# A change to a kernel

A Trainium2 kernel in raw Bass. Each change is traced through the code before it is run; then its result is given, and at the end why.

## The inputs

From the reference program:

~~~python
kernel_name = 'mk_seq_preln_d1_jaxref_r4_d8db09'
~~~

The reference program's inputs, by name, type and shape:

~~~text
L0_attn_x: float32 [8, 1024, 512]
L0_attn_W_to_kv: float32 [128, 512]
L0_attn_W_compress: float32 [64, 128]
L0_attn_ln_gamma: float32 [64]
L0_attn_ln_beta: float32 [64]
L0_attn_W_q_comp: float32 [64, 64]
L0_attn_W_kv_comp: float32 [128, 64]
L0_attn_W_comp2lat: float32 [128, 64]
L0_attn_W_out_res: float32 [512, 128]
L0_attn_b_out_res: float32 [512]
L0_ffn_W1: float32 [2048, 512]
L0_ffn_W2: float32 [512, 2048]
L0_ffn_W3: float32 [2048, 512]
~~~

## The kernel

This version passes the check below. Parts that the changes do not touch are left out, as marked.

~~~python
from collections import namedtuple
from contextlib import ExitStack
import numpy as np
import concourse.bass as bass
from concourse import mybir
F32 = mybir.dt.float32
F32R = mybir.dt.float32r
F16 = mybir.dt.float16
BF16 = mybir.dt.bfloat16
I32 = mybir.dt.int32
ALU = mybir.AluOpType
ACT = mybir.ActivationFunctionType
# ... lines 13 to 15 left out
NH = 16
NK = NS * NH
EPS = 1e-5
WTK, WCT, WQ, WK, WV, WCL, WOR, GB, BIAS, NSM = 0, 512, 576, 640, 704, 832, 896, 1408, 1410, 1922
# ... lines 20 to 36 left out
def one(a):
    return a + 1
def tile_no(a, t):
    return 4 * a + t + 1
# ... lines 41 to 64 left out
    def wait_ge(self, sem, value):
        if self.known.get(sem, 0) < value:
            self.engine.wait_ge(sem, value)
            self.known[sem] = value
class Steps:
    def __init__(self, waits, sem):
        self.waits, self.sem, self.n = waits, sem, 0
# ... lines 72 to 77 left out
def build_kernel(nc, x, xT, w13, w13t, w2, small, cst, tab, wscr, w2scr, w2tmp, out):
    with ExitStack() as ctx:
# ... lines 80 to 97 left out
        Q = sb("Q", [128, 512], F32R)
        Kh = sb("Kh", [128, 1024], F32R)
        Kl = sb("Kl", [128, 1024], F32R)
        V = sb("V", [128, 8, 128], F16)
        xraw = sb("xraw", [128, 2, 512], F32)
        XL2 = sb("XL2", [128, 512], F32R)
        PB = sb("PB", [128, 1024], F32)
        Ph = sb("Ph", [128, 1024], F16)
        Pl = sb("Pl", [128, 1024], F16)
        PT = sb("PT", [128, 2, 1024], F16)
# ... lines 108 to 111 left out
        Mh = sb("Mh", [128, 512], F32R)
        Ml = sb("Ml", [128, 512], F32R)
        bb = sb("bb", [128, 512], F32)
        Wc = sb("Wc", [128, 4, 128], F32R)
        Wph = sb("Wph", [128, 2, 128], F32R)
        Wpl = sb("Wpl", [128, 2, 128], F32R)
        cs = sb("cst_s", [128, NCST], F32)
        id16 = sb("id16", [128, 128], F16)
# ... lines 120 to 124 left out
        PF = ctx.enter_context(nc.psum_tensor("PF", [128, 4, 512], F32))
        PD = ctx.enter_context(nc.psum_tensor("PD", [128, 2, 512], F32))
        X, Y = XY[:, 0:512], XY[:, 512:1024]
# ... lines 128 to 134 stand in the diff
        flat = ring[:, :, :].rearrange("p a b -> p (a b)")
        R, wsm = flat[:, 4096:6144], flat[:, 6144:8192]
# ... lines 137 to 143 stand in the diff
        w2s = W2S[:, :, :, :, :].rearrange("p a b c d -> p (a b c d)")
        PB2 = half[:, 0:2048].bitcast(F32)
        Ph2, Pl2 = half[:, 2048:3072], half[:, 3072:4096]
# ... lines 147 to 165 left out
        def col1(a, t, i):
            c = (64, 192)[a] + 4 * t + i
            return st[:, c:c + 1]
# ... lines 169 to 174 stand in the diff
            return tile_no(a, k) - 4 * PLAIN
        def latent_ready(a):
            return (a_c0, one(a)) if a < PLAIN else (v_c0, one(a) - PLAIN)
        def banks(a):
            return (PF[:, 0, :], PF[:, 1, :]) if a == 0 else (X, Y)
        had, idn, ones = cs[:, HAD:HAD + 128], cs[:, IDN:IDN + 128], cs[:, ONE:ONE + 1]
        idd, msk = cs[:, IDD:IDD + 64], cs[:, MSK:MSK + 128]
        gam, bet = wsm[:, GB:GB + 1], wsm[:, GB + 1:GB + 2]
# ... lines 183 to 197 left out
        def xparts(a, k):
            if a % 2 and k % 2:
                return Q[:, :], XL2[:, :]
# ... lines 201 to 207 left out
            r = home(a, t)
            return ring[:, r, :] if r < 16 else WX[:, t * 512:(t + 1) * 512]
        def xquarter(s, half, k):
# ... lines 211 to 216 stand in the diff
            if s == 0:
                return XF[:, m, i, :].rearrange("p (t f c) -> p f t c", t=4, f=2)
            return staging(i, m).rearrange("p (t c) -> p t c", t=4)
        def staging(i, m):
            return ((Ph[:, :], Pl[:, :]), (PT[:, 0, :], PT[:, 1, :]),
                    tuple(PB[:, h * 512:(h + 1) * 512].bitcast(F16) for h in range(2)))[i % 3][m]
# ... lines 223 to 231 left out
        d_n = [sem(f"d_n{h}") for h in range(7)]
# ... lines 233 to 237 left out
        p_cp, p_ct, p_vt, p_pj = sem("p_cp"), sem("p_ct"), sem("p_vt"), sem("p_pj")
        p_sc, p_tr, p_pv, p_op, p_xt = sem("p_sc"), sem("p_tr"), sem("p_pv"), sem("p_op"), sem("p_xt")
        p_fm, p_wb, p_g2 = sem("p_fm"), sem("p_wb"), sem("p_g2")
        p_gu, p_d = sem("p_gu"), sem("p_d")
        a_xh, a_wc, a_wf, a_id, a_cT, a_c0, a_wph = (sem(f"a_{s}") for s in ("xh", "wc", "wf", "id", "cT", "c0", "wph"))
        a_nm, a_VT, a_kh, a_k2, a_k3, a_qh, a_m = (sem(f"a_{s}") for s in ("nm", "VT", "kh", "k2", "k3", "qh", "m"))
        a_ex, a_ph, a_PT, a_ol, a_xn = sem("a_ex"), sem("a_ph"), sem("a_PT"), sem("a_ol"), sem("a_xn")
        a_fe, a_sq, a_w2, a_sc, a_wh, a_xf = (sem(f"a_{s}") for s in ("fe", "sq", "w2", "sc", "wh", "xf"))
        a_cb, a_p5, a_sb, a_sc2, a_hi = (sem(f"a_{s}") for s in ("cb", "p5", "silB", "silC", "hi"))
        v_step = sem("v_step")
        v_cc, v_xl, v_wc, v_wf, v_pb, v_wg, v_wp = (sem(f"v_{s}") for s in ("cc", "xl", "wc", "wf", "pb", "wg", "wpl"))
        v_c0 = sem("v_c0")
        v_V, v_rk, v_yk, v_rq, v_xq, v_K, v_Q = (sem(f"v_{s}") for s in ("V", "rk", "yk", "rq", "xq", "K", "Q"))
        v_bn, v_ka, v_kg, v_bb, v_M = (sem(f"v_{s}") for s in ("bn", "ka", "kg", "bb", "M"))
# ... lines 252 to 259 left out
        def _(sp):
            w = Waits(sp)
            def load_x(a):
                if tenant(a):
                    w.wait_ge(d_out[home(a, 0) // 4], 64 * tenant(a))
                elif a == 4:
                    w.wait_ge(a_wh, 2 * NH)
# ... lines 267 to 276 stand in the diff
                    sp.dma_start(xrow(a, t), x[(a * 4 + t) * 128:(a * 4 + t + 1) * 128, :]).then_inc(d_x[home(a, t)], 16)
            def load_xT(a, k):
                if a >= 4:
# ... lines 280 to 282 left out
                elif a == 3:
                    w.wait_ge(v_xf, 7)
                elif a == 2 and k < 2:
                    w.wait_ge(p_cp, tile_no(0, 1))
                elif a == 2 and k == 3:
# ... lines 288 to 296 stand in the diff
                w.wait_ge(a_fe, 4 * q + 4)
                sp.dma_start(w2tmp.rearrange("(p b) d -> p (b d)", b=16)[:, q * 2048:(q + 1) * 2048], W2R[q]).then_inc(d_tmp, 16)
            def load_had16():
                w.wait_ge(p_fm, NH)
                sp.dma_start(had, cst[:, NCST:NCST + 128]).then_inc(d_had, 16)
            def load_half(i):
# ... lines 303 to 307 left out
                sp.dma_start(W2R[i % 2].rearrange("p (v d) -> p v d", v=4), rows128[:, v:v + 4, :]).then_inc(d_w2v[i % 2], 16)
            def load_raw(h):
                if h:
                    w.wait_ge(g_wm, 2 * h)
                sp.dma_start(RAW[:, :, :].rearrange("p f c -> p (f c)"), w13t[:, h, :]).then_inc(d_raw, 16)
            def store_forms(h):
                w.wait_ge(a_wh, 2 * h + 2)
                w.wait_ge(v_wl, 2 * h + 2)
                sp.dma_start(wscr[h], WS[:, h % 2].rearrange("p a b c -> p (a b c)")).then_inc(d_wst[h % 2], 16)
            def load_forms(k):
# ... lines 318 to 321 left out
                sp.dma_start(WS[:, h % 2].rearrange("p a b c -> p (a b c)"), wscr[h]).then_inc(d_wld[h % 2], 16)
            def store_w2(i):
                q = (2, 3, 0, 1)[i]
                w.wait_ge(v_w2, 4 * i + 4)
                sp.dma_start(w2scr[q], W2S[:, q % 2].rearrange("p a b c -> p (a b c)")).then_inc(d_w2st[q % 2], 16)
            def load_w2s(q):
                w.wait_ge(d_w2st[q % 2], 32)
                w.wait_ge(p_d, d_no(q - 2, 7))
                sp.dma_start(W2S[:, q % 2].rearrange("p a b c -> p (a b c)"), w2scr[q % 4]).then_inc(d_w2ld[q % 2], 16)
            def store(s, t):
                a = 2 * s + t // 4
                w.wait_ge(v_ev, d_no(4 * s + 3, t))
                sp.dma_start(out[(s * 8 + t) * 128:(s * 8 + t + 1) * 128, :], xrow(a, t % 4)).then_inc(d_out[home(a, 0) // 4], 16)
            def transposes(a, t, h):
# ... lines 336 to 338 left out
                sp.dma_start_transpose(PT[:, h, 0:n].rearrange("p (s c) -> p s c", c=128), (Ph, Pl)[h][:, 0:n]).then_inc(d_PT, 16)
            def load_form(s, i):
                w.wait_ge(p_gu, gu_no(NH * s - 1, i))
                w.wait_ge(a_xf, xf_no(s, i))
                for m in range(2):
                    if m:
                        w.wait_ge(v_xf, xf_no(s, i))
                    sp.dma_start_transpose(XF[:, m, i, :].rearrange("p (b c) -> p b c", c=128), staging(i, m)).then_inc(d_XF[i % 3], 16)
# ... lines 347 to 359 left out
            sp.dma_start(wsm[:, 0:NSM], small).then_inc(d_small, 16)
            for k in range(4):
                load_xT(0, k)
            sp.dma_start(cs[:, :], cst[:, 0:NCST]).then_inc(d_cst, 16)
# ... lines 364 to 366 left out
            sp.dma_start(tabs[:, :], tab).then_inc(d_tab, 16)
# ... lines 368 to 443 left out
        def _(pe):
            w = Waits(pe)
            xfree = yfree = None
            def cproj(a, k):
# ... lines 448 to 455 left out
                pe.matmul(b, Wc[:, k, :], l, start=False, stop=k == 3).then_inc(p_cp, 1)
                xfree = (a_cT, one(a))
            def latent(a):
                nonlocal yfree
                _, b = banks(a)
                xTc = work(a)[2]
                n = 64 if a < PLAIN else 128
                w.wait_ge(a_cT, one(a))
                w.wait_ge(d_cst, 16)
                if a > 1:
                    w.wait_ge(*yfree)
                for t in range(4):
                    m = pe.transpose(b[:, t * 128:t * 128 + n], xTc[0:n, t * 128:(t + 1) * 128], idn[0:n, 0:n])
                m.then_inc(p_ct, 1)
                yfree = latent_ready(a)
            def values(a):
                nonlocal xfree
                b = banks(a)[0].bitcast(F16)
                w.wait_ge(v_V, one(a))
                w.wait_ge(a_id, 1)
                w.wait_ge(a_cT, one(a))
                for t in range(4):
                    m = pe.transpose(b[:, t * 128:(t + 1) * 128], V[:, 4 * (a % 2) + t, :], id16[:, :])
                m.then_inc(p_vt, 1)
            def proj(a):
                nonlocal xfree, yfree
                b0, b1 = banks(a)
                w.wait_ge(a_VT, one(a))
                w.wait_ge(v_wp, 1)
# ... lines 485 to 492 stand in the diff
                nonlocal xfree, yfree
                ns = 4 * (a % 2) + t + 1
                W = max(256, ns * 128)
                w.wait_ge(v_Q, one(a))
                w.wait_ge(a_k2, one(a))
                w.wait_ge(a_k3, one(a))
# ... lines 499 to 501 left out
                q = Q[:, t * 128:(t + 1) * 128]
# ... lines 503 to 507 left out
                m.then_inc(p_sc, 1)
# ... lines 509 to 522 left out
            def outp(a, t):
# ... lines 524 to 528 left out
                pe.matmul(Y, ol[:, :], Ml[:, :], start=False, stop=True).then_inc(p_op, 1)
# ... lines 530 to 551 left out
            def cproj1(a, k):
                nonlocal xfree
                b, _ = banks(a)
                w.wait_ge(*xT_loaded(a, k))
                w.wait_ge(a_wf, 1 if a < 2 else 2)
                if k == 0 and a == 1:
                    w.wait_ge(v_pb, 1)
                elif k == 0 and a:
                    w.wait_ge(*xfree)
                pe.matmul(b[0:64, :], (WcF if a < 2 else WcF2)[:, k, :], xsrc(a, k), start=k == 0, stop=k == 3).then_inc(p_cp, 1)
                xfree = (a_cT, one(a))
            def scores1(a, t):
                f, W = own(a, t), max(256, (4 * a + t + 1) * 128)
                q = Q[:, t * 128:(t + 1) * 128]
                w.wait_ge(v_Q, one(a))
                w.wait_ge(a_k2, one(a))
                w.wait_ge(a_k3, one(a))
# ... lines 569 to 574 left out
                m.then_inc(p_sc, 1)
            def trans1(a, t, g):
                f, n = own(a, t), min(4 * a + t + 1, 4 * g + 4) - 4 * g
                w.wait_ge(v_pl, group_no(a, t, g))
                w.wait_ge(a_ex, tile_no(a, t))
                if g:
                    w.wait_ge(a_PT, group_no(a, t, 0))
                for h in range(2):
                    for s in range(n):
                        i = pe.transpose(f.T.bitcast(F16)[:, (h * n + s) * 128:(h * n + s + 1) * 128],
                                         (f.high, f.low)[h][:, (4 * g + s) * 128:(4 * g + s + 1) * 128], id16[:, :])
                i.then_inc(p_tr, 1)
            def pv1(a, t, g):
                f, ns = own(a, t), 4 * a + t + 1
                n = min(ns, 4 * g + 4) - 4 * g
                w.wait_ge(a_PT, group_no(a, t, g))
                for s in range(n):
                    for h in range(2):
                        i = pe.matmul(f.O, V[:, 4 * g + s, :], f.PT[g][:, (h * n + s) * 128:(h * n + s + 1) * 128],
                                      start=4 * g + s == 0 and h == 0, stop=4 * g + s == ns - 1 and h == 1)
                i.then_inc(p_pv, 1)
            def outp1(a, t):
                f = own(a, t)
                w.wait_ge(v_o, tile_no(a, t))
                w.wait_ge(a_ol, tile_no(a, t))
                w.wait_ge(v_M, 1)
                w.wait_ge(a_m, 4)
                pe.matmul(f.P, f.oh[:, :], Mh[:, :], start=True, stop=False)
                pe.matmul(f.P, f.ol[:, :], Ml[:, :], start=False, stop=True).then_inc(p_op, 1)
            def xtrans1(a, t):
                nonlocal xfree, yfree
                n = tile_no(a, t)
                b, f = ((G, U), (X, Y))[a][t % 2], (xs, xs2)[t % 2]
                w.wait_ge(v_xs, n)
                if t >= 2:
                    w.wait_ge(a_xn, n - 2)
                for j in range(4):
                    i = pe.transpose(b[:, j * 128:(j + 1) * 128], f[:, j * 128:(j + 1) * 128], idn)
                i.then_inc(p_xt, 1)
                xfree = yfree = (a_xn, 8)
            def hadamard(i, free=None):
                if free:
# ... lines 617 to 624 stand in the diff
            def hadamard2(i):
                if i < 2:
                    w.wait_ge(v_s2, 1)
# ... lines 628 to 632 left out
                pe.matmul((G, U)[i % 2], had, W2R[i // 4 % 2][:, i % 4 * 512:(i % 4 + 1) * 512], start=True, stop=True).then_inc(p_fm, 1)
            def scale_rows(h, bank=None, free=None):
                nonlocal yfree
                w.wait_ge(g_dg, 2 * h + 2)
                w.wait_ge(d_cst, 16)
                w.wait_ge(*(free or yfree))
                b = Y if bank is None else bank
                pe.matmul(b[:, 0:256], ones.broadcast_to([128, 128]), dg[:, :], start=True, stop=True).then_inc(p_wb, 1)
                if bank is None:
                    yfree = (a_sc, h + 1)
            def sums():
                w.wait_ge(v_g2, 2)
                w.wait_ge(a_xn, 3)
                pe.matmul(G[:, 0:2], ones.broadcast_to([128, 128]), st[:, 2:4], start=True, stop=True).then_inc(p_g2, 1)
            def product(k, i):
# ... lines 648 to 651 left out
                elif h == 0:
# ... lines 653 to 698 left out
            for k in range(4):
                m = pe.matmul(G[:, k * 64:(k + 1) * 64], R[:, k * 128:(k + 1) * 128], R[:, 512:576], start=True, stop=True)
            m.then_inc(p_cm, 1)
            w.wait_ge(v_wf, 6)
# ... lines 703 to 705 left out
            cproj1(0, 0)
            cproj1(0, 1)
            w.wait_ge(v_ka, 1)
            pe.matmul(U[0:64, :], wsm[:, WCL:WCL + 64], R[:, 0:512], start=True, stop=True).then_inc(p_m, 1)
            cproj1(0, 2)
            w.wait_ge(a_m, 1)
            w.wait_ge(a_wf, 1)
            pe.matmul(G, wsm[0:64, WV:WV + 128], R[0:64, 1088:1600], start=True, stop=True).then_inc(p_m, 1)
            cproj1(0, 3)
            w.wait_ge(a_m, 2)
            pe.matmul(U, bet[0:64, :].broadcast_to([64, 128]), R[0:64, 0:512], start=True, stop=True).then_inc(p_m, 1)
# ... lines 717 to 773 stand in the diff
            pv1(1, 1, 1)
            trans1(1, 2, 1)
            trans1(1, 3, 0)
            pv1(1, 2, 0)
            outp1(1, 1)
            trans1(1, 3, 1)
            pv1(1, 2, 1)
            pv1(1, 3, 0)
            pv1(1, 3, 1)
            outp1(1, 2)
            w.wait_ge(a_fe, NH)
            xtrans1(0, 0)
            outp1(1, 3)
            xtrans1(0, 1)
            xtrans1(0, 2)
            xtrans1(0, 3)
            w.wait_ge(v_x2, 8)
            xtrans1(1, 0)
            xtrans1(1, 1)
            xtrans1(1, 2)
            xtrans1(1, 3)
            for k in range(NK):
                s, h = divmod(k, NH)
                for i in range(7):
# ... lines 798 to 804 left out
                    if s == 0 and f in SCALE_AT:
                        scale_rows(SCALE_AT[f])
# ... lines 807 to 813 left out
        def _(ac):
            w = Waits(ac)
            def conv(a, k):
                w.wait_ge(*xT_loaded(a, k))
                w.wait_ge(p_cp, tile_no(a, k) - 2)
                w.wait_ge(p_sc, tile_no(a - 1, 3))
                ac.activation(xparts(a, k)[0], xsrc(a, k), ACT.Copy).then_inc(a_xh, 1)
            def latent(a):
                w.wait_ge(p_cp, tile_no(a, 3))
                if a > 1:
                    w.wait_ge(v_pl, group_no(a - 1, 3, groups(a - 1) - 1))
                if a > 2 and a % 2 == 0:
                    w.wait_ge(p_gu, gu_no(NH * (a // 2 - 1), 6))
                n = 64 if a < PLAIN else 128
                ac.activation(work(a)[2][0:n, :], banks(a)[0][0:n, :], ACT.Copy).then_inc(a_cT, 1)
            def latent2(a):
                w.wait_ge(p_ct, one(a))
                if a > 1:
                    w.wait_ge(v_pl, group_no(a - 1, 3, groups(a - 1) - 1))
# ... lines 833 to 842 stand in the diff
                w.wait_ge(v_rk, one(a))
                if a:
                    w.wait_ge(p_sc, tile_no(a - 1, 3))
                p = PB2 if a == 1 else PB
                ac.activation(h, p[0:64, 0:512], ACT.Copy).then_inc(a_kh, 1)
                w.wait_ge(a_kh, one(a))
                ac.activation(Kh[64:128, pos:pos + 512], h.bitcast(F32), ACT.Copy).then_inc(a_k2, 1)
            def keys_low(a):
                pos = a % 2 * 512
                w.wait_ge(v_K, one(a))
                ac.activation(Kl[0:64, pos:pos + 512], Kl[64:128, pos:pos + 512].bitcast(F32), ACT.Copy).then_inc(a_k3, 1)
# ... lines 854 to 859 stand in the diff
                w.wait_ge(v_mx, T)
                w.wait_ge(v_pl, group_no(a, t, 0) - 1)
                w.wait_ge(v_Q, one(a))
                ac.activation(PB[:, 0:width], XY[:, 0:width], ACT.Exp, bias=colt(T - 1, 0), scale=0.125,
# ... lines 864 to 866 left out
                for s, e in cuts(width):
                    ac.activation(Ph[:, s:e], PB[:, s:e], ACT.Copy, scale=4096.0).then_inc(a_ph, 1)
            def parts_o(a, t, h, l):
                w.wait_ge(v_oh, tile_no(a, t))
                ac.activation(l[0:64, :], h[0:64, :].bitcast(F32), ACT.Copy).then_inc(a_ol, 1)
            def attention(a, slot):
                if slot < 4 and a >= PLAIN:
                    conv(a, slot)
                if slot == 6:
                    latent(a)
                    latent2(a)
                if slot == 13:
                    values(a)
                if slot == 15:
                    rope_k(a)
                if slot == 16:
                    rope_q(a)
                if slot == 17:
                    keys_low(a)
# ... lines 886 to 888 left out
                        exps(a, t)
                    if at == 4 + groups(a):
                        parts_o(a, t, oh, ol)
# ... lines 892 to 898 stand in the diff
                w.wait_ge(v_mx, n)
                w.wait_ge(v_Q, one(a))
                if a:
                    w.wait_ge(v_pl, before(t))
                ac.activation(f.E[:, 0:width], f.S[:, 0:width], ACT.Exp, bias=col1(a, t, 0), scale=0.125,
                              accum_out=col1(a, t, 1)).then_inc(a_ex, 1)
            def high1(a, t):
                f, n, width = own(a, t), tile_no(a, t), (4 * a + t + 1) * 128
                w.wait_ge(a_ex, n)
                if a:
                    w.wait_ge(p_tr, before(t))
                for s, e in cuts(width):
                    ac.activation(f.high[:, s:e], f.E[:, s:e], ACT.Copy, scale=4096.0).then_inc(a_ph, 1)
            def trans1(a, t, g):
                f = own(a, t)
                k = 2 * (min(4 * a + t + 1, 4 * g + 4) - 4 * g) * 128
                w.wait_ge(p_tr, group_no(a, t, g))
                w.wait_ge(p_pv, before(t) if a else max(0, t - 1))
                ac.activation(f.PT[g][:, 0:k], f.T.bitcast(F16)[:, 0:k], ACT.Copy).then_inc(a_PT, 1)
            def parts_o1(a, t):
                f = own(a, t)
                w.wait_ge(v_oh, tile_no(a, t))
                ac.activation(f.ol[0:64, :], f.oh[0:64, :].bitcast(F32), ACT.Copy).then_inc(a_ol, 1)
            def xtrans1(a, t):
                w.wait_ge(p_xt, tile_no(a, t))
                w.wait_ge(p_cp, 8)
                ac.activation(XS[:, a, :, t * 128:(t + 1) * 128], ((G, U), (X, Y))[a][t % 2].rearrange("p (j c) -> p j c", j=4),
                              ACT.Copy).then_inc(a_xn, 1)
            def square2(q):
                w.wait_ge(d_w2[q], 16)
                if q:
                    w.wait_ge(a_sq, q)
                ac.activation(junk[:, 0:2048], W2R[q], ACT.Square, accum_out=afs[:, 66 + q:67 + q]).then_inc(a_sq, 1)
            def hadamard(i):
                w.wait_ge(p_fm, i + 1)
                w.wait_ge(a_sq, i // 4 + 1)
                ac.activation(W2R[i // 4][:, i % 4 * 512:(i % 4 + 1) * 512], (G, U)[i % 2], ACT.Copy).then_inc(a_fe, 1)
            def split2(i):
# ... lines 937 to 941 left out
                ac.activation(W2S[:, j // 4 % 2, j % 4, 0, :], (G, U)[i % 2], ACT.Copy, scale=afs[:, 32 + j:33 + j]).then_inc(a_w2, 1)
            def scale_rows(h):
                w.wait_ge(p_wb, h + 1)
                w.wait_ge(g_wm, 2 * h)
                ac.activation(sc[:, :], (G, U, Y)[min(h, 2)][:, 0:256], ACT.Copy).then_inc(a_sc, 1)
            def forms_high(h, part):
# ... lines 948 to 954 left out
                ac.activation(WS[:, h % 2, 0, f, :], WF[:, f, :], ACT.Copy).then_inc(a_wh, 1)
            def tokens_high(s, i):
                rows = v_xs if s else a_xn
                if i in (0, 3):
                    w.wait_ge(rows, tile_no(2 * s, 3))
                elif i == 5:
                    w.wait_ge(rows, tile_no(2 * s + 1, 3))
# ... lines 962 to 968 stand in the diff
                    w.wait_ge(d_PT, pt_no(2 * s + 1, 3))
                elif i == 1:
                    w.wait_ge(p_pv, group_no(2 * s + 1, 3, 1))
                else:
                    w.wait_ge(v_pl, group_no(2 * s + 1, 3, 1))
                ac.activation(xpart(s, i, 0), xblock(s, i), ACT.Copy).then_inc(a_xf, 1)
            def copy_b(k):
                w.wait_ge(p_gu, gu_no(k, 0))
                w.wait_ge(v_hA, k)
                ac.activation(PF[:, 1 - k % 2, :], PF[:, k % 2, :], ACT.Copy).then_inc(a_cb, 1)
            def copy_p5(k):
                w.wait_ge(p_gu, gu_no(k, 1))
                w.wait_ge(v_e, k)
                ac.activation(p5[:, :], PF[:, 3, :], ACT.Copy).then_inc(a_p5, 1)
            def silu(k, i):
# ... lines 984 to 986 left out
                ac.activation(SH[:, i, :], PF[:, (1 - k % 2, 2)[i], :], ACT.Silu, scale=afs[:, k % NH:k % NH + 1]).then_inc((a_sb, a_sc2)[i], 1)
            def high(k):
# ... lines 989 to 993 left out
                if k in (2, 3):
                    w.wait_ge(p_cp, tile_no(2, 3))
                ac.activation(H[:, q % 2, k % 4, 0, :], SH[:, :, :].rearrange("p i c -> p (i c)"), ACT.Copy).then_inc(a_hi, 1)
            w.wait_ge(p_cm, 1)
            ac.activation(WcF, G[:, 0:256].rearrange("p (k c) -> p k c", k=4), ACT.Copy).then_inc(a_wf, 1)
            w.wait_ge(d_cst, 16)
            ac.activation(id16[:, :], idn, ACT.Copy).then_inc(a_id, 1)
            w.wait_ge(v_wg, 1)
# ... lines 1002 to 1124 stand in the diff
            tokens_high(0, 3)
            xtrans1(1, 2)
            xtrans1(1, 3)
            def fill(k, j):
# ... lines 1129 to 1133 left out
                if s == 0 and f in SCALE_AT:
                    scale_rows(SCALE_AT[f])
# ... lines 1136 to 1152 left out
            for k in range(NK):
# ... lines 1154 to 1170 left out
                silu(k, 0)
                if k == 0:
                    tokens_high(0, 6)
# ... lines 1174 to 1182 stand in the diff
            w = Waits(ve)
            sv = Steps(w, v_step)
            def newton(v, y, t, steps, k):
# ... lines 1186 to 1209 left out
            def conv(a, k):
                h, l = xparts(a, k)
                w.wait_ge(a_xh, conv_no(a, k))
                w.wait_ge(p_cp, tile_no(a, k) - 2)
                ve.tensor_tensor(l, xsrc(a, k), h.bitcast(F32), ALU.subtract).then_inc(v_xl, 1)
# ... lines 1215 to 1222 left out
            def latent_sum(a):
                c3 = work(a)[0].rearrange("p (t c) -> p t c", t=4)
                w.wait_ge(a_c0, one(a))
                ve.tensor_tensor(c3, lat(a, 1), c3, ALU.add).then_inc(v_c0, 1)
            def squares(a):
                c0b, c1b, _ = work(a)
                w.wait_ge(*latent_ready(a))
                k = sv.mark(ve.tensor_tensor(c1b, c0b, c0b, ALU.mult))
                sv.after(k)
                return sv.mark(ve.tensor_reduce(st[:, 40:44], c1b.rearrange("p (t c) -> p t c", t=4), AX.X, ALU.add))
# ... lines 1233 to 1242 left out
            def norm1_parts(a):
# ... lines 1244 to 1254 left out
                ve.tensor_tensor(vl, cn, vh, ALU.subtract).then_inc(v_V, 1)
            def half_of(i):
                return slice(0, 64) if i else slice(64, 128)
            def rope(a, i):
                pos, p = a % 2 * 512, PB2 if a == 1 else PB
                bank, free = banks(a)[i], (v_xq, v_yk)[i]
                w.wait_ge(p_pj, one(a))
                w.wait_ge(v_V, one(a))
# ... lines 1263 to 1270 left out
            def rope_sum(a, i):
                b = PB2 if a == 1 else PB
                p = b[half_of(i), 0:512]
                w.wait_ge((v_xq, v_yk)[i], 2 * one(a))
                ve.tensor_tensor(p, p, b[half_of(i), 512:1024], ALU.add).then_inc((v_rq, v_rk)[i], 1)
# ... lines 1276 to 1341 left out
            kept = {}
# ... lines 1343 to 1403 left out
            def parts_o1(a, t):
                f, n = own(a, t), tile_no(a, t)
                w.wait_ge(p_pv, group_no(a, t, groups(a) - 1))
                if n > 2:
                    w.wait_ge(p_op, n - 2)
                ve.tensor_copy(f.oh[:, :], f.O).then_inc(v_oh, 1)
                w.wait_ge(v_oh, n)
                ve.tensor_tensor(f.ol[64:128, :], f.O[0:64, :], f.oh[0:64, :].bitcast(F32), ALU.subtract).then_inc(v_o, 1)
            def outp1(a, t):
                f, n, xt = own(a, t), tile_no(a, t), xrow(a, t)
                w.wait_ge(p_op, n)
                w.wait_ge(v_ri, n)
                w.wait_ge(g_bias, n)
                ve.scalar_tensor_tensor(xt, f.P, col1(a, t, 2), xt, ALU.mult, ALU.add).then_inc(v_x2, 1)
                w.wait_ge(v_x2, n)
                kept["x2"] = sv.mark(ve.bn_stats(st[:, 160 + 6 * t:166 + 6 * t], xt))
# ... lines 1420 to 1426 left out
            def scales(h0, h1):
                n2, e2, f2 = (b.rearrange("p (i h) -> p i h", i=2)[:, :, h0:h1] for b in (st[:, 96:128], sti[:, 16:48], st[:, 128:160]))
                w.wait_ge(a_nm, 2 * h1)
                kept["scales"] = half_exponent(e2, n2, 0)
                sv.after(kept["scales"])
                power(f2, e2, -1.0, 204.0).then_inc(v_sc1, 1)
# ... lines 1433 to 1465 left out
            def split2(i):
# ... lines 1467 to 1470 left out
                ve.scalar_tensor_tensor(W2S[:, j // 4 % 2, j % 4, 1, :], (G, U)[i % 2], afs[:, 32 + j:33 + j], W2S[:, j // 4 % 2, j % 4, 0, :],
                                        ALU.mult, ALU.subtract).then_inc(v_w2, 1)
            def forms_low(h, part):
                w.wait_ge(a_wh, 2 * h + part + 1)
                f = slice(0, 4) if part == 0 else slice(4, 7)
                ve.tensor_tensor(WS[:, h % 2, 1, f, :], WF[:, f, :], WS[:, h % 2, 0, f, :], ALU.subtract).then_inc(v_wl, 1)
            def tokens_low(s, i):
                w.wait_ge(a_xf, xf_no(s, i))
                ve.tensor_tensor(xpart(s, i, 1), xblock(s, i), xpart(s, i, 0), ALU.subtract).then_inc(v_xf, 1)
            def tokens_sum(s, i):
# ... lines 1481 to 1485 left out
                ve.tensor_tensor(xblock(s, i), u, v, ALU.subtract).then_inc(v_t, 1)
# ... lines 1487 to 1504 left out
            def low_part(k):
# ... lines 1506 to 1509 left out
                ve.tensor_tensor(H[:, q % 2, k % 4, 1, :], SH[:, :, :].rearrange("p i c -> p (i c)"), H[:, q % 2, k % 4, 0, :],
                                 ALU.subtract).then_inc(v_lo, 1)
# ... lines 1512 to 1529 left out
            ve.tensor_scalar(R[:, 0:512], wsm[:, WTK:WTK + 512], m1, None, ALU.subtract).then_inc(v_cc, 1)
            sv.after(k2)
            ve.tensor_scalar(R[:, 512:576], wsm[:, WCT:WCT + 64], m2, None, ALU.subtract).then_inc(v_cc, 1)
            for i, base in enumerate((WQ, WK)):
                src = wsm[:, base:base + 64]
                ve.tensor_scalar(wf[:, i, 0:64], src, 1.0, None, ALU.mult).then_inc(v_wf, 1)
                ve.tensor_scalar(wf[:, i, 64:96], src[:, 32:64], -1.0, None, ALU.mult).then_inc(v_wf, 1)
                ve.tensor_scalar(wf[:, i, 96:128], src[:, 0:32], 1.0, None, ALU.mult).then_inc(v_wf, 1)
            w.wait_ge(v_wf, 6)
            ve.tensor_scalar(wg, wf, gam, None, ALU.mult).then_inc(v_wg, 1)
            w.wait_ge(p_cm, 1)
            ve.tensor_tensor(R[:, 0:512], wsm[:, WTK:WTK + 512], wsm[:, WOR:WOR + 512], ALU.add).then_inc(v_ka, 1)
            w.wait_ge(a_wph, 1)
            w.wait_ge(v_wg, 1)
            ve.tensor_tensor(Wpl[:, :, :], wg, Wph[:, :, :].bitcast(F32), ALU.subtract).then_inc(v_wp, 1)
# ... lines 1545 to 1547 left out
            ve.tensor_tensor(Wc[:, :, 64:128], WcF, Wc[:, :, 0:64].bitcast(F32), ALU.subtract).then_inc(v_wc, 1)
            kept["stats"] = xstats(0, range(4))
            w.wait_ge(a_m, 2)
            ve.tensor_scalar(R[:, 576:1088], R[:, 0:512], gam, None, ALU.mult).then_inc(v_kg, 1)
            w.wait_ge(p_m, 3)
            ve.tensor_tensor(bb[:, :], U, wsm[:, BIAS:BIAS + 512], ALU.add).then_inc(v_bb, 1)
            kept["squares"] = squares(0)
            norm1(0)
            norm1_root(0)
            norm1_parts(0)
            kept["stats"] = xstats(1, range(4))
# ... lines 1559 to 1570 stand in the diff
            norm1_parts(1)
            max1(0, 0)
# ... lines 1573 to 1579 stand in the diff
            rope(1, 0)
            rope_sum(1, 0)
            rope_low(1, 1)
            low1(0, 1)
# ... lines 1584 to 1589 stand in the diff
            outp1(0, 0)
            parts_o1(0, 2)
            low1(1, 0)
            parts_o1(0, 3)
            outp1(0, 1)
            outp1(0, 2)
            max1(1, 1)
            outp1(0, 3)
            parts_o1(1, 0)
# ... lines 1599 to 1601 left out
            outp1(1, 0)
# ... lines 1603 to 1610 left out
            parts_o1(1, 1)
            factors(0, 4)
            outp1(1, 1)
            parts_o1(1, 2)
            parts_o1(1, 3)
            outp1(1, 2)
# ... lines 1617 to 1707 left out
        def _(gp):
            w = Waits(gp)
            def bias(a, ts):
                for t in ts:
                    w.wait_ge(v_bn, tile_no(a, t))
                    w.wait_ge(v_bb, 1)
                    gp.tensor_tensor(xrow(a, t), xrow(a, t), bb[:, :], ALU.add).then_inc(g_bias, 1)
# ... lines 1715 to 1721 left out
            def forms(h):
                w.wait_ge(a_sc, h + 1)
# ... lines 1724 to 1733 left out
                gp.tensor_tensor(WF[:, 2, :], WF[:, 0, :], WF[:, 2, :], ALU.subtract).then_inc(g_s, 1)
                gp.tensor_tensor(WF[:, 5, :], WF[:, 4, :], WF[:, 0, :], ALU.subtract).then_inc(g_s, 1)
                w.wait_ge(g_s, 4 * h + 3)
                gp.tensor_tensor(WF[:, 6, :], WF[:, 1, :], WF[:, 5, :], ALU.subtract).then_inc(g_s, 1)
            def attention(a, slot):
# ... lines 1739 to 1749 stand in the diff
                s, h = divmod(k, NH)
                for j in range(7):
                    f = 7 * h + j
# ... lines 1753 to 1772 left out
def kernel(L0_attn_x, L0_attn_W_to_kv, L0_attn_W_compress, L0_attn_ln_gamma, L0_attn_ln_beta, L0_attn_W_q_comp,
# ... lines 1774 to 1779 left out
    w13 = np.stack([a(w).reshape(NH, 128, 512).transpose(1, 0, 2) for w in (L0_ffn_W1, L0_ffn_W3)], 2)
    w13 = w13.reshape(128, NH, 1024)
# ... lines 1782 to 1804 left out
~~~

## The check

Each version is built for the chip and then run in the instruction-level simulator with its race detector on. The run must end, and the outputs must be finite and agree with the reference within bounds. A version can fail by a data race, a semaphore race, a deadlock, NaN or inf, wrong values, a read of memory that it has not written, or a refusal by the build. The simulator fills memory that was never written with NaN and refuses most reads of bytes that still belong to an earlier tile.

## Change 1, to the kernel above

~~~diff
--- before.py
+++ after.py
@@ -128,7 +128,6 @@
         X16, Y16 = X.bitcast(F16), Y.bitcast(F16)
         WF = WX[:, 0:1792].rearrange("p (f c) -> p f c", f=7)
         dg = WX[:, 1792:2048]
-        VT = Q
         G, U = PD[:, 0, :], PD[:, 1, :]
         rows = XF[:, :, :, :].rearrange("p a b c -> p (a b c)").bitcast(F32).rearrange("p (h c) -> p h c", h=7)
         junk = WS[:, 1].rearrange("p b c d -> p (b c d)").bitcast(BF16)
@@ -137,7 +136,7 @@
         xs = wsm[:, 0:512]
         wf = R[:, 576:832].rearrange("p (i c) -> p i c", i=2)
         wg = R[:, 832:1088].rearrange("p (i c) -> p i c", i=2)
-        WcF, WcF2 = (b.rearrange("p (k c) -> p k c", k=4) for b in (R[:, 1600:1856], wsm[:, WOR:WOR + 256]))
+        WcF, WcF2 = (b.rearrange("p (k c) -> p k c", k=4) for b in (R[:, 1600:1856], wsm[:, WCT:WCT + 256]))
         s16 = SH[:, 0, :].bitcast(F16)
         hd = SH[:, 1, :]
         half, other = (b.rearrange("p b c d -> p (b c d)") for b in (H[:, 0], H[:, 1]))
@@ -169,6 +168,8 @@
         def work(a):
             b = PB2 if a == 1 else PB
             return b[:, 0:256], b[:, 256:512], b[:, 512:1024]
+        def vt(a):
+            return XL2[:, :] if a == 1 else Q[:, :]
         def lat(a, i):
             return banks(a)[1].rearrange("p (t c) -> p t c", t=4)[:, :, 64 * i:64 * i + 64]
         def conv_no(a, k):
@@ -211,6 +212,9 @@
             if s == 0:
                 return XS[:, half, 2 * k:2 * k + 2, :].rearrange("p f (t c) -> p f t c", t=4)
             return XS[:, half, :, k * 256:(k + 1) * 256]
+        def norm_row(h):
+            o = (4096, 5120, 7168)[max(h - 13, 0)]
+            return rows[:, h % 7, :] if h < 13 else flat[:, o:o + 1024]
         def xblock(s, i):
             return xquarter(s, *XPLACE[i])
         def xpart(s, i, m):
@@ -267,10 +271,7 @@
                     w.wait_ge(v_wl, 2 * NH)
                     w.wait_ge(p_wb, NH)
                 elif a >= 2:
-                    w.wait_ge(v_bb, 1)
-                    w.wait_ge(v_M, 1)
-                    w.wait_ge(a_m, 4)
-                    w.wait_ge(p_cp, 8)
+                    w.wait_ge(a_nm, 2 * NH)
                     w.wait_ge(p_xt, 8)
                     w.wait_ge(p_cp, tile_no(a, 0) - 1)
                 for t in range(4):
@@ -288,9 +289,14 @@
                     w.wait_ge(p_pv, group_no(1, 2, 1))
                 sp.dma_start(xsrc(a, k), xT[a, :, k, :]).then_inc(xT_loaded(a, k)[0], 16)
             def norm_rows(h):
+                if h >= 13:
+                    w.wait_ge(v_bb, 1)
+                    w.wait_ge(v_M, 1)
+                    w.wait_ge(a_m, 4)
+                    w.wait_ge(p_cp, 8)
                 if h >= 7:
                     w.wait_ge(a_nm, 2 * (h - 7) + 2)
-                sp.dma_start(rows[:, h % 7, :], w13[:, h, :]).then_inc(d_n[h % 7], 16)
+                sp.dma_start(norm_row(h), w13[:, h, :]).then_inc(d_n[h % 7], 16)
             def load_w2(q):
                 sp.dma_start(W2R[q], w2[:, q * 2048:(q + 1) * 2048]).then_inc(d_w2[q], 16)
             def store_half(q):
@@ -485,8 +491,8 @@
                 w.wait_ge(a_wph, 1)
                 w.wait_ge(*latent_ready(a))
                 for i, b in ((1, b1), (0, b0)):
-                    pe.matmul(b, Wph[:, i, :], VT[:, :], start=True, stop=False)
-                    m = pe.matmul(b, Wpl[:, i, :], VT[:, :], start=False, stop=True)
+                    pe.matmul(b, Wph[:, i, :], vt(a), start=True, stop=False)
+                    m = pe.matmul(b, Wpl[:, i, :], vt(a), start=False, stop=True)
                 m.then_inc(p_pj, 1)
                 yfree, xfree = (v_yk, 2 * one(a)), (v_xq, 2 * one(a))
             def scores(a, t):
@@ -617,8 +623,8 @@
                     w.wait_ge(*free)
                 elif i >= 2:
                     w.wait_ge(a_fe, i - 1)
-                if i in (10, 11):
-                    w.wait_ge(a_sc, i - 9)
+                if i in (8, 9):
+                    w.wait_ge(a_sc, i - 7)
                 w.wait_ge(d_w2[i // 4], 16)
                 w.wait_ge(d_cst, 16)
                 pe.matmul((G, U)[i % 2], had, W2R[i // 4][:, i % 4 * 512:(i % 4 + 1) * 512], start=True, stop=True).then_inc(p_fm, 1)
@@ -717,57 +723,57 @@
             latent(0)
             cproj1(1, 0)
             cproj1(1, 1)
+            cproj1(1, 2)
+            cproj1(1, 3)
+            latent(1)
             hadamard(0, (a_m, 2))
+            values(0)
+            proj(0)
             hadamard(1, (v_bb, 1))
             hadamard(2)
-            values(0)
             hadamard(3)
-            proj(0)
-            cproj1(1, 2)
-            cproj1(1, 3)
-            hadamard(4)
-            hadamard(5)
-            latent(1)
-            hadamard(6)
             scores1(0, 0)
             scores1(0, 1)
             scores1(0, 2)
             scores1(0, 3)
+            hadamard(4)
             values(1)
+            proj(1)
+            hadamard(5)
+            hadamard(6)
+            trans1(0, 0, 0)
+            pv1(0, 0, 0)
             hadamard(7)
-            proj(1)
-            hadamard(8)
-            hadamard(9)
-            trans1(0, 0, 0)
-            scale_rows(0, G, (a_fe, 9))
-            pv1(0, 0, 0)
-            hadamard(10)
             trans1(0, 1, 0)
             scores1(1, 0)
             pv1(0, 1, 0)
             trans1(0, 2, 0)
-            outp1(0, 0)
             trans1(0, 3, 0)
             pv1(0, 2, 0)
-            scale_rows(1, U, (a_fe, 10))
+            outp1(0, 0)
             pv1(0, 3, 0)
+            scale_rows(0, G, (a_fe, 7))
             outp1(0, 1)
+            hadamard(8)
             trans1(1, 0, 0)
             outp1(0, 2)
-            hadamard(11)
             scores1(1, 1)
             trans1(1, 0, 1)
             outp1(0, 3)
+            scale_rows(1, U, (a_fe, 8))
             pv1(1, 0, 0)
             pv1(1, 0, 1)
-            hadamard(12)
+            hadamard(9)
+            hadamard(10)
             scores1(1, 2)
             outp1(1, 0)
             trans1(1, 1, 0)
-            hadamard(13)
+            hadamard(11)
+            hadamard(12)
             scores1(1, 3)
             trans1(1, 1, 1)
             pv1(1, 1, 0)
+            hadamard(13)
             hadamard(14)
             hadamard(15)
             trans1(1, 2, 0)
@@ -833,10 +839,10 @@
                 ac.activation(work(a)[0].rearrange("p (t c) -> p t c", t=4), lat(a, 0), ACT.Copy).then_inc(a_c0, 1)
             def values(a):
                 w.wait_ge(p_vt, one(a))
-                if a:
+                if a > 1:
                     w.wait_ge(p_pj, one(a) - 1)
                     w.wait_ge(p_sc, tile_no(a - 1, 3))
-                ac.activation(VT[:, :], banks(a)[0].bitcast(F16)[:, 0:512], ACT.Copy, scale=1.0 / 256).then_inc(a_VT, 1)
+                ac.activation(vt(a), banks(a)[0].bitcast(F16)[:, 0:512], ACT.Copy, scale=1.0 / 256).then_inc(a_VT, 1)
             def rope_k(a):
                 pos = a % 2 * 512
                 h = Kh[0:64, pos:pos + 512]
@@ -854,6 +860,8 @@
             def rope_q(a):
                 p = PB2 if a == 1 else PB
                 w.wait_ge(v_rq, one(a))
+                if a == 1:
+                    w.wait_ge(p_sc, tile_no(0, 3))
                 ac.activation(Q[64:128, :], p[64:128, 0:512], ACT.Copy).then_inc(a_qh, 1)
             def exps(a, t):
                 T, width = tile_no(a, t), (4 * (a % 2) + t + 1) * 128
@@ -892,7 +900,7 @@
             def norms(h, i):
                 w.wait_ge(d_n[h % 7], 16 * (h // 7 + 1))
                 c = 96 + i * 16 + h
-                r = rows[:, h % 7, i * 512:(i + 1) * 512]
+                r = norm_row(h)[:, i * 512:(i + 1) * 512]
                 ac.activation(r, r, ACT.Square, accum_out=st[:, c:c + 1]).then_inc(a_nm, 1)
             def exps1(a, t):
                 f, n, width = own(a, t), tile_no(a, t), (4 * a + t + 1) * 128
@@ -962,7 +970,7 @@
                 else:
                     w.wait_ge(v_t, 4 * s + {1: 1, 4: 2, 2: 3, 6: 4}[i])
                 if s == 0:
-                    w.wait_ge(a_nm, 2 * NH)
+                    w.wait_ge(a_nm, 26)
                 elif i >= 3:
                     w.wait_ge(d_XF[i % 3], xload_no(s, i - 3))
                 elif i == 0:
@@ -1002,123 +1010,117 @@
             ac.activation(Wph[:, :, :], wg, ACT.Copy).then_inc(a_wph, 1)
             w.wait_ge(a_wf, 1)
             ac.activation(Wc[:, :, 0:64], WcF, ACT.Copy).then_inc(a_wc, 1)
-            w.wait_ge(v_ka, 1)
-            ac.activation(WcF2, WcF, ACT.Copy).then_inc(a_wf, 1)
             w.wait_ge(p_m, 1)
             ac.activation(R[0:64, 1088:1600], U[0:64, :], ACT.Copy).then_inc(a_m, 1)
             w.wait_ge(p_m, 2)
             ac.activation(R[:, 0:512], G, ACT.Copy).then_inc(a_m, 1)
+            w.wait_ge(v_wf, 6)
+            ac.activation(WcF2, WcF, ACT.Copy).then_inc(a_wf, 1)
             latent(0)
             latent2(0)
+            latent(1)
             square2(0)
+            values(0)
+            latent2(1)
             hadamard(0)
             square2(1)
             hadamard(1)
-            values(0)
+            rope_k(0)
             hadamard(2)
-            square2(2)
+            rope_q(0)
             norms(0, 0)
-            hadamard(3)
             norms(0, 1)
             norms(1, 0)
-            rope_k(0)
-            latent(1)
+            keys_low(0)
+            hadamard(3)
             norms(1, 1)
-            w.wait_ge(v_kg, 1)
-            ac.activation(Mh[:, :], R[:, 576:1088], ACT.Copy).then_inc(a_m, 1)
-            ac.activation(Ml[64:128, :], R[64:128, 576:1088], ACT.Copy).then_inc(a_m, 1)
-            latent2(1)
-            rope_q(0)
-            keys_low(0)
-            hadamard(4)
             norms(2, 0)
             norms(2, 1)
             norms(3, 0)
             norms(3, 1)
+            values(1)
+            exps1(0, 0)
+            hadamard(4)
+            exps1(0, 1)
+            high1(0, 0)
+            exps1(0, 2)
+            high1(0, 1)
             hadamard(5)
+            exps1(0, 3)
+            high1(0, 2)
+            high1(0, 3)
+            rope_k(1)
             hadamard(6)
-            norms(4, 0)
-            exps1(0, 0)
-            exps1(0, 1)
-            values(1)
-            exps1(0, 2)
-            high1(0, 0)
-            high1(0, 1)
-            high1(0, 2)
-            exps1(0, 3)
-            high1(0, 3)
+            trans1(0, 0, 0)
+            rope_q(1)
+            keys_low(1)
+            trans1(0, 1, 0)
+            w.wait_ge(v_kg, 1)
+            ac.activation(Mh[:, :], R[:, 576:1088], ACT.Copy).then_inc(a_m, 1)
+            ac.activation(Ml[64:128, :], R[64:128, 576:1088], ACT.Copy).then_inc(a_m, 1)
+            trans1(0, 2, 0)
+            trans1(0, 3, 0)
+            parts_o1(0, 0)
             hadamard(7)
-            hadamard(8)
-            rope_k(1)
-            trans1(0, 0, 0)
-            scale_rows(0)
-            norms(4, 1)
-            rope_q(1)
-            norms(5, 0)
-            keys_low(1)
-            norms(5, 1)
-            trans1(0, 1, 0)
-            norms(6, 0)
-            hadamard(9)
-            parts_o1(0, 0)
-            hadamard(10)
-            trans1(0, 2, 0)
             exps1(1, 0)
-            trans1(0, 3, 0)
             high1(1, 0)
             parts_o1(0, 1)
+            scale_rows(0)
             parts_o1(0, 2)
+            norms(4, 0)
+            parts_o1(0, 3)
+            norms(4, 1)
+            trans1(1, 0, 0)
+            square2(2)
+            hadamard(8)
+            trans1(1, 0, 1)
             scale_rows(1)
-            norms(6, 1)
-            norms(7, 0)
-            trans1(1, 0, 0)
-            parts_o1(0, 3)
-            square2(3)
-            norms(7, 1)
-            trans1(1, 0, 1)
-            norms(8, 0)
+            norms(5, 0)
+            norms(5, 1)
             exps1(1, 1)
             high1(1, 1)
             parts_o1(1, 0)
-            norms(8, 1)
+            hadamard(9)
+            hadamard(10)
+            norms(6, 0)
+            norms(6, 1)
+            square2(3)
             forms_high(0, 0)
             forms_high(0, 1)
-            norms(9, 0)
+            norms(7, 0)
             hadamard(11)
-            norms(9, 1)
+            norms(7, 1)
+            trans1(1, 1, 0)
+            norms(8, 0)
             hadamard(12)
-            trans1(1, 1, 0)
-            norms(10, 0)
-            hadamard(13)
-            norms(10, 1)
+            norms(8, 1)
             exps1(1, 2)
             high1(1, 2)
+            hadamard(13)
+            norms(9, 0)
             exps1(1, 3)
             trans1(1, 1, 1)
             high1(1, 3)
             trans1(1, 2, 0)
-            norms(11, 0)
             hadamard(14)
             trans1(1, 2, 1)
             parts_o1(1, 1)
             trans1(1, 3, 0)
-            norms(11, 1)
             hadamard(15)
             trans1(1, 3, 1)
+            norms(9, 1)
+            parts_o1(1, 2)
+            norms(10, 0)
+            parts_o1(1, 3)
+            norms(10, 1)
+            xtrans1(0, 0)
+            norms(11, 0)
+            xtrans1(0, 1)
+            norms(11, 1)
+            xtrans1(0, 2)
             norms(12, 0)
-            parts_o1(1, 2)
+            xtrans1(0, 3)
             norms(12, 1)
-            norms(13, 0)
-            parts_o1(1, 3)
-            norms(13, 1)
-            xtrans1(0, 0)
-            norms(14, 0)
-            xtrans1(0, 1)
-            norms(14, 1)
-            xtrans1(0, 2)
-            norms(15, 0)
-            xtrans1(0, 3)
-            norms(15, 1)
             tokens_high(0, 0)
             xtrans1(1, 0)
             xtrans1(1, 1)
@@ -1174,9 +1176,18 @@
                 fill(k, 3)
                 fill(k, 4)
                 silu(k, 1)
+                if k == 0:
+                    norms(13, 0)
+                    norms(13, 1)
                 fill(k, 5)
+                if k == 0:
+                    norms(14, 0)
+                    norms(14, 1)
                 if k % 4 < 3:
                     fill(k, 6)
+                if k == 0:
+                    norms(15, 0)
+                    norms(15, 1)
             high(NK - 1)
         @block.vector
         def _(ve):
@@ -1559,12 +1570,9 @@
             rope(0, 1)
             rope_sum(0, 1)
             rope(0, 0)
+            rope_sum(0, 0)
+            kept["squares"] = squares(1)
             rope_low(0, 1)
-            rope_sum(0, 0)
-            w.wait_ge(a_m, 3)
-            w.wait_ge(v_kg, 1)
-            ve.tensor_tensor(Ml[0:64, :], R[0:64, 576:1088], Mh[0:64, :].bitcast(F32), ALU.subtract).then_inc(v_M, 1)
-            kept["squares"] = squares(1)
             rope_low(0, 0)
             norm1(1)
             norm1_root(1)
@@ -1573,7 +1581,6 @@
             max1(0, 1)
             max1(0, 2)
             max1(0, 3)
-            scales(0, 4)
             rope(1, 1)
             rope_sum(1, 1)
             low1(0, 0)
@@ -1584,6 +1591,10 @@
             rope_low(1, 0)
             low1(0, 2)
             low1(0, 3)
+            scales(0, 4)
+            w.wait_ge(a_m, 3)
+            w.wait_ge(v_kg, 1)
+            ve.tensor_tensor(Ml[0:64, :], R[0:64, 576:1088], Mh[0:64, :].bitcast(F32), ALU.subtract).then_inc(v_M, 1)
             parts_o1(0, 0)
             max1(1, 0)
             parts_o1(0, 1)
@@ -1739,11 +1750,13 @@
                 if slot in (12, 13):
                     w.wait_ge(v_V, one(a))
                     bias(a, (2 * slot - 24, 2 * slot - 23))
+            w.wait_ge(v_V, one(0))
+            bias(0, range(4))
+            w.wait_ge(v_V, one(1))
+            bias(1, range(4))
             diagonals(0)
             diagonals(1)
             forms(0)
-            bias(0, range(4))
-            bias(1, range(4))
             forms(1)
             diagonals(2)
             for k in range(NK):
~~~

### Trace

1. Hunks in order.
- `VT = Q` goes; `vt(a)` gives `XL2` for a == 1, otherwise `Q`.
- `WcF2` moves from `wsm[:, 896:1152]` to `wsm[:, 512:768]`.
- `norm_row(h)`: h < 13 keeps `rows`; h = 13, 14, 15 use `flat` at 4096, 5120, 7168.
- `load_x` for a = 2, 3 swaps four waits for `a_nm` 32; `norm_rows` gains those four for h >= 13.
- `proj` reads `vt(a)`. `hadamard` waits on `a_sc` at i = 8, 9.
- PE, ACT and DVE prologues are reordered. ACT `values` drops two waits for a = 1, and `rope_q(1)` gains `p_sc` 4.
- `tokens_high` waits `a_nm` 26; norms 13 to 15 move into k == 0 after `silu(0, 1)`.
- DVE `scales(0, 4)` and the `Ml` low half move later. Pool runs bias before diagonals.

2. `WcF2` now covers WCT (512 to 575), WQ, WK and the first 64 columns of WV (704 to 767). Could the copy overwrite weights still needed? WCT is read for `R[:, 512:576]`, ahead of the six `v_wf` operations on DVE; R[:, 512:576] then feeds the `p_cm` matmuls, and ACT waited on `p_cm`. WQ and WK are read by the `v_wf` operations, and `w.wait_ge(v_wf, 6)` stands before the copy. WV is read by the second `p_m` matmul, and `w.wait_ge(p_m, 2)` precedes the copy. WCL begins at 832, untouched. `a_wf` still reaches 2 for the reader in `cproj1`.

3. Norm rows 13 to 15 in the ring: 4096..5119 is R[0:1024], 5120..6143 is R[1024:2048], 7168..8191 is wsm[1024:2048]. Row 15 misses `WcF2`, now at flat 6656..6911, and `xs` at 6144..6655. Row 13 covers R[0:512] (read for `p_m` 3, which `v_bb` follows) and part of R[576:1088] (read by `a_m` 3, 4 and `v_M`). Row 14 covers R[1088:1600] and WcF at 1600..1855, last read by `cproj1(1, 3)`: `p_cp` 8. Its copy to `WcF2` precedes the `a_m` 3 and 4 operations on ACT, a strict FIFO queue by the Trainium skill. Row 15 covers WOR, gamma, beta and BIAS: `v_ka` is waited before `p_m` 1, beta sits in `p_m` 3, gamma in `v_kg` before `v_M`, BIAS in `v_bb`. All four waits stand in `norm_rows`. Where `xs2` lies is not printed.

4. Norm counts. h = 13: slot 6, `d_n[6]` 32; h = 14: slot 0, 48; h = 15: slot 1, 48. `norm_rows(14)` waits `a_nm` 16, so h = 7, the previous load on that semaphore, was consumed. `tokens_high(0, i)` writes XF, which holds only rows 0 to 12: 13 × 2 = 26, the new constant. `load_x(2)` and `load_x(3)` overwrite the ring and wait `a_nm` 32, which covers rows 13 to 15; the dropped four waits are implied, since those rows were loaded behind them. `p_xt` 8 stays.

5. `vt(1)` in XL2: does `values(1)` need the dropped waits? They protected Q from `proj(0)` and `scores1(0, 3)`. XL2 is written by ACT, then read by `proj(1)` after `a_VT` 2. Q is next written by `rope_q(1)`, and `w.wait_ge(p_sc, tile_no(0, 3))` = 4 now guards it; `v_rq` 2 follows `p_pj` 2, so `proj(0)` is also over. The `rope_low` waits and any alias of XL2 in `own` are unprinted. `values(2)` still waits `p_pj` 2 and `p_sc` 8. XL2 and Q share shape and F32R, so the operands are legal.

6. Banks G and U. `scale_rows(0, G, (a_fe, 7))`: the last matmul in G is i = 6, evacuated as the seventh `a_fe`. `hadamard(8)` then waits `a_fe` 7 and `a_sc` 1. `scale_rows(1, U, (a_fe, 8))` follows i = 7; `hadamard(9)` waits `a_fe` 8 and `a_sc` 2. ACT `min(h, 2)` reads the same banks, G then U. `hadamard(0, (a_m, 2))` and `hadamard(1, (v_bb, 1))` keep their guards. No bank is shared unguarded.

7. Early cycles between queues. PE runs `latent(1)` after `cproj1(1, 3)`; ACT `latent(1)` waits `p_cp` 8 and precedes `square2(0)`. DVE `squares(1)` now stands before `rope_low(0, 1)` and needs `a_c0` 2; ACT `latent2(1)` stands ahead of `rope_k(0)`. `scores1(0, *)` needs `keys_low(0)`, placed before `hadamard(3)`, and PE `hadamard(3)` waits only `a_fe` 2. PE `hadamard(4)` waits `a_fe` 3, met by ACT `hadamard(2)`. DVE `rope(1, 1)` needs `p_pj` 2, hence ACT `values(1)`, whose predecessors are norms 0 to 3. This part makes progress.

8. Middle. DVE `scales(0, 4)` waits `a_nm` 8, supplied by norms(3, 1). `Ml` waits `a_m` 3, issued by ACT after `trans1(0, 1, 0)`; that needs `low1(0, 1)`, earlier on DVE. Pool bias waits `v_V` 2, from `norm1_parts(1)`, before `max1(0, 0)`; diagonals(0) then follow for PE `scale_rows(0)`. ACT `scale_rows(0)` comes after `exps1(1, 0)`, which needs `max1(1, 0)` and `scores1(1, 0)`, earlier on PE.

9. Does moving `outp1(0, 0)` behind `pv1(0, 2, 0)` lose an ordering? Formerly its `v_o` 1 wait stood ahead of pv1(0, 2). If `f.O` rotated over two places, pv1(0, 3) would have needed a wait for `v_o` 2 too, yet the passing version issued it before `outp1(0, 1)` with no such wait. Two-way rotation is therefore unlikely; the definition of `own` is left out, so an alias cannot be shown either way.

10. Late prologue. ACT `scale_rows(1)` waits `g_wm` 2 from `forms(0)`, after `a_sc` 1; only norms 0 to 4 stand before it, so SP can advance through `norm_rows(11)`. Where `load_raw(0)` stands on SP is not printed. PE `hadamard(11)`, 12 and 13 wait `a_fe` 10, 11, 12, met by ACT hadamards 9, 10, 11; PE `hadamard(15)` waits 14, met by ACT 13. `square2(2)` and `square2(3)` stand before hadamards 8 and 12.

11. Main loop. `a_nm` 32 now comes after `silu(0, 1)`. Any DVE `scales` up to head 16, or SP `load_x(2)`, placed before work that `silu(0, 1)` needs would hang. Those calls lie in lines 1617 to 1707 and 347 to 359, left out. The printed first factors cover heads 0 to 3, which `silu(0, 1)` reads as column 0, so no printed line requires the late norms earlier.

12. Weighing: printed lines give no fault. The main doubt is a hang over the late `a_nm` 32, then an unseen alias of `xs2` or XL2. The riskiest new access is the norm-row DMA over R and wsm, closed by the `v_bb`, `v_M`, `a_m` 4 and `p_cp` 8 waits in `norm_rows`. The forecast is a pass.

Verdict before the run: it passes the check (chance of passing: 66 in 100).

### Result

The version passed the check. It also gave the right result on a Trainium2 chip.

## Why change 1 passed

A near version failed with a semaphore race:

~~~text
SemaphoreRace: Activation (I-13084) waits for semaphore $139 d_n0 >= 32, which can be met by SP (I-86) (incremented it to 32) and also by SP (I-106) (incremented it to 48): on hardware the wait may pass after either.
~~~

From that version to this one:

~~~diff
--- before.py
+++ after.py
@@ -295,5 +295,5 @@
                     w.wait_ge(a_m, 4)
                     w.wait_ge(p_cp, 8)
-                elif h >= 7:
+                if h >= 7:
                     w.wait_ge(a_nm, 2 * (h - 7) + 2)
                 sp.dma_start(norm_row(h), w13[:, h, :]).then_inc(d_n[h % 7], 16)
~~~

The weakest place is the semaphore `d_n[h % 7]`, which `norm_rows` still shares among rows seven apart although `norm_row` now gives rows 13 to 15 their own bytes in the ring. Row 14 uses `d_n[0]`, as rows 0 and 7 do, and raises it to 48. Since its destination is no longer `rows[:, 0, :]`, no overwrite of data calls for a wait on row 7. The wait on the semaphore calls for it: `norms(7, 0)` waits `d_n[0]` at 32, and row 14's increment must be ordered after that wait or after row 7's increments.

In this version `if h >= 7:` applies to 13, 14 and 15 too, so `norm_rows(14)` waits `a_nm` 16. ACT raises `a_nm` in order, two per row, so 16 means that both norms of row 7 have passed their wait.

The near version had `elif h >= 7:`, so rows 13 to 15 took only the four ring waits. The message shows it: ACT waits `d_n0 >= 32`, which SP's I-86 (to 32) or I-106 (to 48) can meet. I-106 is thus row 14's load and I-86 row 7's. The rule is the message's; the DMA page gives the ground for it, since increments of two DMAs in flight on one semaphore can together fill a count before the earlier one has landed.

The trace in hindsight. The forecast was right. Step 4 decided it: "`norm_rows(14)` waits `a_nm` 16, so h = 7, the previous load on that semaphore, was consumed". Recounted: 2 * (14 - 7) + 2 = 16; rows 13 and 15 wait 14 and 18. It did not mark this as the riskiest place; step 12 named only the four ring waits, which the near version also had. Steps 3, 5, 9, 10 and 11 left doubts on unprinted lines (`xs2`, `own`, `load_raw(0)`, the users of the late `a_nm`); step 9 partly guessed at the rotation of `f.O`. The pass settles for the simulator that no hang or race followed from them; the chip run shows the right result on the chip.

To carry over. When some loads on a rotating semaphore get new buffers, keep for each a wait that the semaphore's previous load was consumed, or at least has landed, even though no bytes are reused any more.
